# A change to a kernel

A Trainium2 kernel in raw Bass. Each change is traced through the code before it is run; then its result is given, and at the end why.

## The inputs

From the reference program:

~~~python
kernel_name = 'mk_seq_preln_d1_jaxref_r4_f59a8b'
~~~

The reference program's inputs, by name, type and shape:

~~~text
L0_attn_inputs: float32 [2, 1024, 1024]
L0_attn_conv_w: float32 [3, 1024, 768]
L0_attn_conv_b: float32 [768]
L0_attn_wq: float32 [256, 16, 64]
L0_attn_bq: float32 [16, 64]
L0_attn_wk: float32 [256, 16, 64]
L0_attn_bk: float32 [16, 64]
L0_attn_wv: float32 [256, 16, 64]
L0_attn_bv: float32 [16, 64]
L0_attn_wo: float32 [16, 64, 256]
L0_attn_bo: float32 [256]
L0_attn_proj_w: float32 [256, 1024]
L0_attn_proj_b: float32 [1024]
L0_ffn_W_base: float32 [1024, 1024]
L0_ffn_b_base: float32 [1024]
L0_ffn_lora_A: float32 [16, 8, 1024]
L0_ffn_lora_B: float32 [16, 1024, 8]
L0_ffn_router_W: float32 [16, 1024]
L0_ffn_router_b: float32 [16]
L0_ffn_domain_prior: float32 [16]
L0_ffn_active: int32 [4]
~~~

## The kernel

This version passes the check below. Parts that the changes do not touch are left out, as marked.

~~~python
import math
from contextlib import ExitStack
import concourse.bass as bass
from concourse import mybir
F32 = mybir.dt.float32
F32R = mybir.dt.float32r
I32 = mybir.dt.int32
ALU = mybir.AluOpType
ACT = mybir.ActivationFunctionType
AX_X = mybir.AxisListType.X
P = 128
N, L, DM = 2, 1024, 1024
W, H, DH = 256, 16, 64
TOK = N * L
DC = DM // P
MC = 3 * W // P
WC = W // P
LT = L // P
QUADS = L // 4
QT = N * QUADS
NV = 4
EPS = 1e-5
HW_ = H * DH
GB = 2
GT = GB * P
BANK = 512
E_TOT, E_ACT, RANK = 16, 4, 8
ER = E_ACT * RANK
PRIOR_EPS = 1e-12
LORA_SCALE = 16.0 / 8.0
MASKED = -1e30
def wait(eng, sem, count):
    if isinstance(count, int) and count <= 0:
        return
    eng.wait_ge(sem, count)
class Space:
    def __init__(self, nc, ctx, prefix):
        self.nc, self.ctx, self.prefix = nc, ctx, prefix
    def sb(self, name, shape, dtype=F32):
        return self.ctx.enter_context(self.nc.sbuf_tensor(f"{self.prefix}_{name}", shape, dtype))
    def ps(self, name, shape):
        return self.ctx.enter_context(self.nc.psum_tensor(f"{self.prefix}_{name}", shape, F32))
    def sem(self, name):
        return self.ctx.enter_context(self.nc.semaphore(f"{self.prefix}_{name}"))
def three_pass(pe, out, w_hi, w_lo, x_hi, x_lo, first, last):
    pe.matmul(out, w_hi, x_hi, start=first, stop=False)
    pe.matmul(out, w_hi, x_lo, start=False, stop=False)
    return pe.matmul(out, w_lo, x_hi, start=False, stop=last)
def size_of(shape):
    return -(-4 * math.prod(shape[1:]) // 32) * 32
def place(nc, offset, tensors):
    out = []
    for name, shape, dtype in tensors:
        out.append(nc.alloc_sbuf_tensor_at(name, shape, dtype, offset=offset))
        offset += size_of(shape)
    return out
def stepped(t, offset, *dims):
    whole = t[:]
    return bass.AP(whole.tensor, whole.offset + offset, [whole.ap[0], *dims])
def network(nc, ident, x, conv_w, conv_b, wq, wk, wv, wo, pw, bq, bk, bv, bo, pb, w_base, b_base, lora_a, lora_b, router_w, router_b,
            prior, active, c_dram, m_dram, x1, out):
    DUOS = MC // 2
    NP4 = DC // 2
    NA = N * DUOS * NP4
    NK = MC * NP4
    AW, RR, WR, ST = 4, 3, 2, 4
    DVE_SCALES = (2, 5, LT - 1)
    ROW = 4 * (QUADS + 1) - 1
    P0, P1, P2, P3 = 0, QUADS + 1, 2 * (QUADS + 1), 3 * (QUADS + 1)
    O0, O1, O2, O3 = 0, 1, 2, 3
    C_A, C_B = -1.0 / 6.0, 1.0 / 12.0
    EARLY = 4
    TURN_AT = {4: (0, 1), 5: (2, 3), 6: (4, 5), 7: (6, 7)}
    LAST = MC - 1
    def act_scaled(n, j):
        return LT + j + 1 - len(DVE_SCALES) if n else sum(i not in DVE_SCALES for i in range(j + 1))
    NG = TOK // GT
    NP = H // 2
    NJ = NP * NG
    UN = 2 * GB
    OC = HW_ // P
    VT = GB * HW_ // BANK
    YT = GB * DM // BANK
    SC, NRM, TR, PV, OT, AO = 2, 3, 4, 5, 5, 6
    HEAD = 3
    def v_unit(g, i):
        n = i - 3
        return n if g < NG and 0 <= n < VT else None
    def y_unit(g, i):
        e, n = (g - 1, 0) if i == NP - 1 else (g - 2, i + 1)
        return (e, n) if 0 <= e < NG and n < YT else None
    def vcols(n):
        return n % 2, slice(n // 2 * BANK, (n // 2 + 1) * BANK)
    def ycols(n):
        return n // 2, slice(n % 2 * BANK, (n % 2 + 1) * BANK)
    TT = TOK // P
    Z = ER + E_ACT
    WZ = Z + DM
    NB = 3
    COLS = ((0, 354), (354, 708), (708, WZ))
    OFF = (Z, 0, 0)
    OUT = tuple((lo + off - Z, hi - Z) for (lo, hi), off in zip(COLS, OFF))
    KB = 3 * ER + 2
    XS = 4
    with ExitStack() as ctx:
        sp = Space(nc, ctx, "net")
        CHUNK = size_of([P, NV, QT])
        base = nc.sbuf_base
        XH = base
        XL = XH + size_of([P, DC * N * ROW])
        RAW = XL + DC * CHUNK
        WEIGHTS = RAW + size_of([P, RR, 2, 5, P])
        MZ = WEIGHTS + 2 * size_of([P, WR, 2, NV, P])
        SH = MZ + size_of([P, 2, QT])
        WQK = size_of([P, 2, WC, HW_])
        CY = SH + 2 * WQK
        sp.sb("arena", [P, (CY - base + 2 * size_of([P, MC, GT])) // 4])
        bqk_c, bv_c, bcb_c, mhalf = sp.sb("bqk_c", [P, 2, OC]), sp.sb("bv_c", [P, OC]), sp.sb("bcb_c", [P, WC + MC]), sp.sb("mhalf", [P, 1])
        bo_c, cb_c = bcb_c[:, 0:WC], bcb_c[:, WC:WC + MC]
        xT, = place(nc, XH, (("xT", [P, DC * N * ROW], F32),))
        x_hi, = place(nc, XH, (("x_hi", [P, DC, NV, QT], F32R),))
        xn, = place(nc, XL, (("xn", [P, N, LT, DM], F32),))
        u, = place(nc, XL, (("u", [P, DC, NV, QT], F32),))
        x_lo, = place(nc, XL, (("x_lo", [P, DC, NV, QT], F32R),))
        raw, w_hi, w_lo, scratch = place(nc, RAW, (("raw", [P, RR, 5, 2, P], F32), ("w_hi", [P, WR, NV, 2, P], F32R),
                                                   ("w_lo", [P, WR, NV, 2, P], F32R), ("scratch", [P, 2, QT], F32)))
        cyz, = place(nc, RAW, (("cyz", [P, TOK // P, 4, P // 4], F32),))
        maz, = place(nc, MZ, (("maz", [P, 2, QT], F32),))
        wa, = place(nc, WEIGHTS, (("wa", [P, AW, 2, 2, 2, P], F32),))
        ua, = place(nc, SH, (("ua", [P, DC, 2, QT], F32),))
        stage, cstats, cmv, cvareps, crstd, cshift = place(nc, CY, (
            ("stage", [P, ST, 2, QUADS], F32), ("cstats", [P, 2, 6], F32), ("cmv", [P, N, LT, 2], F32), ("cvareps", [P, N, LT], F32),
            ("crstd", [P, N, LT], F32), ("cshift", [P, N, LT], F32)))
        cya, maa = place(nc, CY, (("cya", [P, TOK // P, 4, P // 4], F32), ("maa", [P, 2, QT], F32)))
        cy = [cya] * LAST + [cyz]
        ma = [maa] * LAST + [maz]
        wqk_hi, wqk_lo, c_raw, c0_hi = place(nc, SH, (("wqk_hi", [P, 2, WC, HW_], F32R), ("wqk_lo", [P, 2, WC, HW_], F32R),
                                                      ("c_raw", [P, MC, GT], F32), ("c0_hi", [P, MC, GT], F32R)))
        wqk_raw, = place(nc, SH + WQK, (("wqk_raw", [P, 2, WC, HW_], F32),))
        c_lo, qf, kf = place(nc, XH, (("c_lo", [P, 2, MC, GT], F32R), ("qf", [P, 2, GT], F32), ("kf", [P, 2, GT], F32)))
        pr, pT, mask, negmax, rsum, rrec, ba_c, a_raw, r_raw, act_sb, lbias, logp, lsum, stats, mv, vareps, rstd, logit, fnegmax, expl, esum, erec, alpha, az = \
            place(nc, XL, (
                ("pr", [P, 4, UN, P], F32), ("pT", [P, 2, GB, 2 * P], F32), ("mask", [P, P], F32), ("negmax", [P, 2, UN], F32),
                ("rsum", [P, 2, UN], F32), ("rrec", [P, 4, UN], F32), ("ba_c", [P, WC], F32),
                ("a_raw", [P, DC, ER], F32), ("r_raw", [P, E_ACT, DC], F32), ("act_sb", [1, E_ACT], I32), ("lbias", [P, 2, E_ACT], F32),
                ("logp", [P, E_ACT], F32), ("lsum", [P, E_ACT], F32), ("stats", [P, 2, 2, 6], F32), ("mv", [P, 2, 2], F32),
                ("vareps", [P, 2, 1], F32), ("rstd", [P, 2, 1], F32), ("logit", [P, E_ACT], F32), ("fnegmax", [P, 1], F32),
                ("expl", [P, E_ACT], F32), ("esum", [P, 1], F32), ("erec", [P, 1], F32), ("alpha", [P, E_ACT], F32), ("az", [P, ER], F32)))
        wv_hi, wv_lo = place(nc, XH + 2 * CHUNK, (("wv_hi", [P, WC, HW_], F32R), ("wv_lo", [P, WC, HW_], F32R)))
        wv_raw, = place(nc, XH + 3 * CHUNK, (("wv_raw", [P, WC, HW_], F32),))
        vf, a_hi, a_lo, oT_hi, oT_lo = place(nc, XL + 2 * CHUNK, (
            ("vf", [P, GB, HW_], F32), ("a_hi", [P, WC, GT], F32R), ("a_lo", [P, WC, GT], F32R),
            ("oT_hi", [P, 2, GT], F32R), ("oT_lo", [P, 2, GT], F32R)))
        wo_hi, wo_lo = place(nc, XH + 4 * CHUNK, (("wo_hi", [P, OC, W], F32R), ("wo_lo", [P, OC, W], F32R)))
        wo_raw, = place(nc, XH + 5 * CHUNK, (("wo_raw", [P, OC, W], F32),))
        pw_hi, pw_lo = place(nc, XL + 4 * CHUNK, (("pw_hi", [P, WC, DM], F32R), ("pw_lo", [P, WC, DM], F32R)))
        pw_raw, = place(nc, XL + 5 * CHUNK, (("pw_raw", [P, WC, DM], F32),))
        xr, c1_hi, azs, azsT = place(nc, XH + 6 * CHUNK, (
            ("xr", [P, GB, DM], F32), ("c1_hi", [P, MC, GT], F32R), ("azs", [P, 2, KB], F32R), ("azsT", [KB, 2, P], F32R)))
        pb_r, x1t_0, x1t_1, fxn_0 = place(nc, XL + 6 * CHUNK, (("pb_r", [P, DM], F32), ("x1t_0", [P, DM], F32), ("x1t_1", [P, DM], F32),
                                                               ("fxn_0", [P, DM], F32)))
        c_hi = (c0_hi, c1_hi)
        fw_lo, = place(nc, RAW, (("fw_lo", [P, DC, WZ], F32R),))
        fw_raw, = place(nc, RAW, (("fw_raw", [P, DC, WZ], F32),))
        fw_hi, x1t_2, x1t_3 = place(nc, SH, (("fw_hi", [P, DC, WZ], F32R), ("x1t_2", [P, DM], F32), ("x1t_3", [P, DM], F32)))
        x1t = (x1t_0, x1t_1, x1t_2, x1t_3)
        fxn_1, = place(nc, XL, (("fxn_1", [P, DM], F32),))
        fxn = (fxn_0, fxn_1)
        xT_hi, xT_lo = place(nc, XH + 2 * CHUNK, (("xT_hi", [P, 2, DC, P], F32R), ("xT_lo", [P, 2, DC, P], F32R)))
        y, = place(nc, XL + 2 * CHUNK, (("y", [P, 2, DM], F32),))
        b_raw, b_hi, b_lo, b_stack = place(nc, XH, (("b_raw", [ER + 1, DM], F32), ("b_hi", [ER + 1, DM], F32R), ("b_lo", [ER + 1, DM], F32R),
                                                    ("b_stack", [KB, DM], F32R)))
        psum = sp.ps("psum", [P, 8, BANK])
# ... lines 174 to 182 left out
        yp = (tuple(psum[:, b] for b in (1, 2, 4)), tuple(psum[:, b] for b in (5, 6, 3)))
        x_loaded = [[sp.sem(f"x_loaded{n}_{j}") for j in range(LT)] for n in range(N)]
        wa_loaded = [sp.sem(f"wa_loaded{i}") for i in range(AW)]
        raw_loaded = [sp.sem(f"raw_loaded{i}") for i in range(RR)]
# ... lines 187 to 206 left out
        def turned(n, j):
            i = 2 * (j % 4) if n == 0 else 2 * (j % 2)
            return psum[:, i:i + 2]
        def duo_acc(d, mi):
            return psum[:, 4 + 2 * (d % 2) + mi]
        def pair(c, n, first, second):
            row = (N * c + n) * ROW
            return stepped(xT, row + first, (second - first, 2), (1, QUADS))
        def both(c, first, second):
            return stepped(xT, N * c * ROW + first, (second - first, 2), (ROW, N), (1, QUADS))
        def by_plane(t):
            return t.rearrange("p (b i k) -> p b k i", k=4, i=32)
        def planes_of(t):
            return t.rearrange("p (b k i) -> p b k i", k=4, i=32)
        def is_step(jj):
            return 0 <= jj < NJ
        @block.sync
        def _(sync):
            def load_x(n, j):
                sync.dma_start(xn[:, n, j], x[n, j * P:(j + 1) * P, :]).then_inc(x_loaded[n][j], 16)
            def load_wa(a):
                q, p = a // NP4 % DUOS, a % NP4
                wait(sync, s["a_done"], a - AW + 1)
                sync.dma_start(wa[:, a % AW], conv_w[2 * q:2 * q + 2, p, :, 1:3].rearrange("m p t c f -> p m t c f")).then_inc(wa_loaded[a % AW], 16)
            def store_m(d, mi):
                i, n, q = 2 * d + mi, d // DUOS, d % DUOS
                sync.wait_ge(s["a_evac"], i + 1)
                sync.dma_start(m_dram[2 * q + mi, :, :, n * QUADS:(n + 1) * QUADS], stage[:, i % ST]).then_inc(a_stored[i % ST], 16)
            def load_raw(k):
                m, p = k // NP4, k % NP4
                wait(sync, s["w_lo_ready"], k - RR + 1)
                sync.dma_start(raw[:, k % RR, 0:3], conv_w[m, p]).then_inc(raw_loaded[k % RR], 16)
            def load_m(m):
                sync.dma_start(ma[m][:], m_dram[m]).then_inc(s["ma_loaded"], 16)
            def store_c(m):
                sync.wait_ge(s["cy_ready"], m + 1)
                sync.dma_start(c_dram[m], cy[m][:].rearrange("p n k i -> p (n k i)")).then_inc(s["c_stored"], 16)
            def load_c(g):
                sync.dma_start(c_raw[:], c_dram[:, :, GT * g:GT * (g + 1)].rearrange("m p l -> p m l")).then_inc(s["c_loaded"], 16)
            def first_slot(a):
                if a + AW < NA:
                    load_wa(a + AW)
                if a % NP4 == 0 and a:
                    store_m(a // NP4 - 1, 0)
                    store_m(a // NP4 - 1, 1)
                if a >= NA - RR - 4 and a < NA - 4:
                    load_raw(a - (NA - RR - 4))
# ... lines 254 to 282 left out
            def x_rows(t, g):
                return t[GT * g:GT * (g + 1), :].rearrange("(k p) d -> p k d", p=P)
            def load_tile(t):
                sync.wait_ge(s["x1_stored"], 16 * (t // GB + 1))
                sync.dma_start(x1t[t % XS][:], x1[t * P:(t + 1) * P]).then_inc(f_loaded[t % XS], 16)
            def attention_step(g, i):
# ... lines 289 to 327 left out
                if (g, i) == (9, 0):
                    sync.wait_ge(s["b_split_lo"], 1)
                    sync.wait_ge(s["sc_done"], NJ)
                    for part, r0, r1, at in ((b_hi, 0, ER, 0), (b_hi, 0, ER, ER), (b_lo, 0, ER, 2 * ER),
                                             (b_hi, ER, ER + 1, 3 * ER), (b_lo, ER, ER + 1, 3 * ER + 1)):
                        sync.dma_start(b_stack[at:at + r1 - r0, :].bitcast(F32), part[r0:r1, :].bitcast(F32)).then_inc(s["b_stacked"], 16)
            for j in range(LT):
                load_x(0, j)
            for a in range(AW):
                load_wa(a)
            for j in range(LT):
                load_x(1, j)
            sync.dma_start(cb_c[:], conv_b).then_inc(s["bias_loaded"], 16)
# ... lines 341 to 354 left out
        def _(pool):
            def power(n, j):
                pool.wait_ge(s["var_ready"], LT * n + j + 1)
                pool.tensor_tensor(crstd[:, n, j:j + 1], cvareps[:, n, j:j + 1], mhalf[:], ALU.pow).then_inc(s["rstd_ready"], 1)
            def mix(k):
                r = raw[:, k % RR]
                pool.wait_ge(s["pre_ready"], k + 1)
                pool.tensor_tensor(r[:, 2:5:2], r[:, 1:4:2], r[:, 2:5:2], ALU.add).then_inc(s["ef_ready"], 1)
            def c_low(g, h):
                m = slice(3 * h, 3 * h + 3)
                pool.wait_ge(s["c_hi_ready"], 2 * (g - 1) + h + 1)
                wait(pool, s["qk_done"], NP * (g - 1))
                wait(pool, s["v_done"], VT * (g - 1))
                pool.tensor_tensor(c_lo[:, g % 2, m], c_raw[:, m], c_hi[g % 2][:, m], ALU.subtract).then_inc(s["c_lo_ready"], 1)
            def tile_power(t):
                pool.wait_ge(s["fvar_ready"], t + 1)
                pool.tensor_tensor(rstd[:, t % 2], vareps[:, t % 2], mhalf[:], ALU.pow).then_inc(s["frstd_ready"], 1)
# ... lines 372 to 389 left out
            for n in range(N):
                for j in range(LT):
                    power(n, j)
            for k in range(NK):
# ... lines 394 to 403 left out
            def store(t):
                pool.wait_ge(s["y_ready"], NB * (t + 1))
                pool.dma_start(out[t * P:(t + 1) * P], y[:, t % 2]).then_inc(y_stored[t % 2], 16)
# ... lines 407 to 413 left out
        def _(act):
            def scale(n, j):
                act.wait_ge(s["shift_ready"], act_scaled(n, j))
                act.activation(xn[:, n, j], xn[:, n, j], ACT.Identity, bias=cshift[:, n, j:j + 1], scale=crstd[:, n, j:j + 1]).then_inc(s["xn_act"], 1)
            def tile_out(n, j):
                act.wait_ge(s["transposed"], LT * n + j + 1)
                planes = stepped(xT, n * ROW + 32 * j, (N * ROW, DC), (QUADS + 1, 4), (1, 32))
                act.activation(planes, turned(n, j).rearrange("p b (c t k) -> p (b c) k t", k=4, t=32), ACT.Copy).then_inc(s["xT_ready"], 1)
            def first_out(d):
                act.wait_ge(s["a_done"], NP4 * (d + 1))
                for mi in range(2):
                    i = 2 * d + mi
                    wait(act, a_stored[i % ST], 16 * (i // ST))
                    act.activation(stage[:, i % ST].rearrange("p v i -> p (v i)"), duo_acc(d, mi), ACT.Copy).then_inc(s["a_evac"], 1)
            def high_input(c):
                act.wait_ge(s["u_ready"], c + 1)
                act.activation(x_hi[:, c], u[:, c], ACT.Copy).then_inc(s["x_hi_ready"], 1)
            def pre_scale(k):
                r = raw[:, k % RR]
                act.wait_ge(raw_loaded[k % RR], 16 * (k // RR + 1))
                act.activation(r[:, 3], r[:, 1], ACT.Copy, scale=0.5)
                act.activation(r[:, 4], r[:, 2], ACT.Copy, scale=2.0).then_inc(s["pre_ready"], 1)
            def high_weight(k):
                act.wait_ge(s["mix_ready"], k + 1)
                if k < WR:
                    act.wait_ge(s["a_done"], NA - AW + k + 1)
                else:
                    act.wait_ge(s["unit_done"], k - WR + 1)
                act.activation(w_hi[:, k % WR], raw[:, k % RR, 1:5], ACT.Copy).then_inc(s["w_hi_ready"], 1)
            def evacuate(m):
# ... lines 444 to 449 left out
                if m == LAST:
                    act.wait_ge(s["w_lo_ready"], NK)
                else:
                    wait(act, s["c_stored"], 16 * m)
                a = acc[m % 2]
# ... lines 455 to 457 left out
            def conv_slot(k):
# ... lines 459 to 464 left out
                if k + 2 < NK:
                    pre_scale(k + 2)
                if k in (10, 14):
                    i = (k - 10) // 4
                    act.wait_ge(s["qk_w_loaded"], 16 * 2)
                    act.activation(wqk_hi[:, i], wqk_raw[:, i], ACT.Copy).then_inc(s["qk_w_hi_ready"], 1)
                if k == NK - 1:
                    high_values()
                    act.wait_ge(s["early_loaded"], 16 * 5)
                    act.activation(c0_hi[:, 0:LAST], c_raw[:, 0:LAST], ACT.Copy).then_inc(s["c0_hi_ready"], 1)
            def last_c():
                act.wait_ge(s["head_ready"], 1)
                act.activation(c0_hi[:, LAST], cyz[:, 0:GB].rearrange("p b k i -> p (b k i)"), ACT.Copy).then_inc(s["c5_hi_ready"], 1)
            def attention_step(g, i):
                J = NP * g + i
                jj = J - OT
                if is_step(jj):
                    act.wait_ge(s["o_done"], jj + 1)
                    wait(act, s["a_step"], jj - 1)
                    act.activation(oT_hi[:, jj % 2], op.rearrange("p b t -> p (b t)"), ACT.Copy).then_inc(s["oT_hi_ready"], 1)
                jj = J - TR
                if is_step(jj):
                    act.wait_ge(s["pT_done"], jj + 1)
                    wait(act, s["o_done"], jj - 1)
                    act.activation(pT[:, jj % 2].rearrange("p b t -> p (b t)"), ptp, ACT.Copy).then_inc(s["pT_ready"], 1)
                jj = J - SC
                if is_step(jj):
                    act.wait_ge(s["max_ready"], jj + 1)
                    wait(act, s["rrec_ready"], jj - 1)
                    for un in range(UN):
                        e = act.activation(pr[:, jj % 4, un], pr[:, jj % 4, un], ACT.Exp, bias=negmax[:, jj % 2, un:un + 1], scale=-1.0,
                                           accum_out=rsum[:, jj % 2, un:un + 1])
                    e.then_inc(s["exp_ready"], 1)
                if is_step(J):
                    act.wait_ge(s["qk_done"], J + 1)
                    wait(act, s["sc_done"], J - 1)
                    act.activation(qf[:, J % 2], qkp[:, 0], ACT.Identity, bias=bqk_c[:, 0, i:i + 1])
                    act.activation(kf[:, J % 2], qkp[:, 1], ACT.Identity, bias=bqk_c[:, 1, i:i + 1]).then_inc(s["qk_ready"], 1)
                if g + 1 < NG and i in (3, 4):
                    m = slice(3 * (i - 3), 3 * (i - 3) + 3)
                    act.wait_ge(s["c_loaded"], 16 * (g + 1))
                    act.activation(c_hi[(g + 1) % 2][:, m], c_raw[:, m], ACT.Copy).then_inc(s["c_hi_ready"], 1)
                n = v_unit(g, i)
                if n is not None:
                    k, cols = vcols(n)
                    act.wait_ge(s["v_done"], VT * g + n + 1)
                    act.activation(vf[:, k, cols], vy[n % 2], ACT.Copy).then_inc(s["v_ready"], 1)
                if i == 5 and 0 <= g - 1 < NG:
                    act.wait_ge(s["a_step"], NP * g)
                    wait(act, s["yy_done"], YT * (g - 1))
                    for d in range(WC):
                        a = act.activation(by_plane(a_hi[:, d]), planes_of(ap_[:, d]), ACT.Identity, bias=ba_c[:, d:d + 1])
                    a.then_inc(s["a_hi_ready"], 1)
                if (g, i) == (0, 4):
                    act.wait_ge(s["wo_loaded"], 16)
                    for k in range(2):
                        act.activation(wo_hi[:, 4 * k:4 * k + 4], wo_raw[:, 4 * k:4 * k + 4], ACT.Copy).then_inc(s["wo_hi_ready"], 1)
                if (g, i) in ((1, 1), (1, 2)):
                    act.wait_ge(s["pw_loaded"], 16)
                    act.activation(pw_hi[:, i - 1], pw_raw[:, i - 1], ACT.Copy).then_inc(s["pw_hi_ready"], 1)
            def high_values():
                act.wait_ge(s["wv_loaded"], 16)
                for k in range(WC):
                    act.activation(wv_hi[:, k], wv_raw[:, k], ACT.Copy).then_inc(s["wv_hi_ready"], 1)
            def high_dense(c):
                act.wait_ge(s["qk_done"], NJ)
                act.wait_ge(s["fw_loaded"], 16 * DC)
                act.activation(fw_hi[:, c, Z:WZ], fw_raw[:, c, Z:WZ], ACT.Copy).then_inc(s["fw_hi_ready"], 1)
            def tile_xT(t):
                for h in range(2):
                    act.wait_ge(s["fturned"], 2 * t + h + 1)
                    if h == 0:
                        wait(act, s["y_done"], NB * (t - 1))
                    act.activation(xT_hi[:, t % 2, 4 * h:4 * h + 4].rearrange("p c t -> p (c t)"), tp[h], ACT.Copy).then_inc(s["xT_hi_ready"], 1)
            def drain_step(J):
                if J == NJ:
                    high_dense(0)
                if J == NJ + 1:
                    high_dense(1)
                if J == NJ + 2:
                    act.wait_ge(s["az_loaded"], 32 * E_ACT)
                    act.activation(fw_hi[:, :, 0:ER], a_raw[:], ACT.Copy)
                    act.activation(fw_hi[:, :, ER:Z], r_raw[:].rearrange("p e c -> p c e"), ACT.Copy).then_inc(s["az_split_hi"], 1)
                    high_dense(2)
                    high_dense(3)
                if J == NJ + 3:
                    high_dense(4)
                    tile_xT(0)
                if J == NJ + 4:
                    high_dense(5)
                    high_dense(6)
                    high_dense(7)
                if J == NJ + 5:
                    act.wait_ge(s["logp_in"], 1)
                    act.activation(logp[:], lbias[:, 1], ACT.Ln).then_inc(s["logp_ready"], 1)
                if J == NJ + 6:
                    act.wait_ge(s["b_loaded"], 16 * (E_ACT + 1))
                    act.activation(b_hi[:], b_raw[:], ACT.Copy).then_inc(s["b_split_hi"], 1)
            for j in range(LT):
                if j not in DVE_SCALES:
                    scale(0, j)
                if j:
                    tile_out(0, j - 1)
            tile_out(0, LT - 1)
            first_out(0)
            for j in range(3):
                scale(1, j)
            tile_out(1, 0)
            tile_out(1, 1)
            for j in range(3, 6):
                scale(1, j)
            tile_out(1, 2)
            tile_out(1, 3)
            for j in range(6, LT):
                scale(1, j)
            for j in range(4, LT):
                tile_out(1, j)
            first_out(1)
            first_out(2)
            for c in range(3):
                high_input(c)
            first_out(3)
            for c in range(3, 5):
                high_input(c)
            first_out(4)
            high_input(5)
            pre_scale(0)
            pre_scale(1)
            high_weight(0)
            high_input(6)
            first_out(5)
            for k in range(NK):
                conv_slot(k)
            evacuate(LAST)
            attention_step(0, 0)
            attention_step(0, 1)
            last_c()
            attention_step(0, 2)
            for J in range(HEAD, NJ):
                attention_step(J // NP, J % NP)
            for J in range(NJ, NJ + NP):
                attention_step(J // NP, J % NP)
                drain_step(J)
            for t in range(TT):
                act.wait_ge(s["fmax_ready"], t + 1)
                act.activation(expl[:], logit[:], ACT.Exp, bias=fnegmax[:], accum_out=esum[:]).then_inc(s["fexp_ready"], 1)
                act.wait_ge(s["azT_done"], t + 1)
                wait(act, s["y_done"], NB * (t - 1))
                act.activation(azsT[:, t % 2], yp[1 - t % 2][0][0:KB, 0:P], ACT.Copy).then_inc(s["azsT_ready"], 1)
                if t + 1 < TT:
                    tile_xT(t + 1)
        @block.vector
        def _(dve):
            def statistics(n, j):
                k = LT * n + j
                dve.wait_ge(x_loaded[n][j], 16)
                wait(dve, s["mv_done"], k)
                dve.bn_stats(cstats[:, 0], xn[:, n, j, 0:DM // 2])
                dve.bn_stats(cstats[:, 1], xn[:, n, j, DM // 2:DM]).then_inc(s["stats_done"], 1)
                dve.wait_ge(s["stats_done"], k + 1)
                dve.bn_aggr(cmv[:, n, j], cstats[:]).then_inc(s["mv_done"], 1)
                dve.wait_ge(s["mv_done"], k + 1)
                dve.tensor_scalar(cvareps[:, n, j:j + 1], cmv[:, n, j, 1:2], EPS, None, ALU.add).then_inc(s["var_ready"], 1)
            def finish(n, j):
                dve.wait_ge(s["rstd_ready"], LT * n + j + 1)
                if n == 0 and j in DVE_SCALES:
                    dve.tensor_scalar(xn[:, n, j], xn[:, n, j], cmv[:, n, j, 0:1], crstd[:, n, j:j + 1], ALU.subtract, ALU.mult).then_inc(s["xn_dve"], 1)
                else:
                    dve.scalar_tensor_tensor(cshift[:, n, j:j + 1], cmv[:, n, j, 0:1], -1.0, crstd[:, n, j:j + 1], ALU.mult, ALU.mult).then_inc(s["shift_ready"], 1)
            def first_inputs(n, c):
                cols = slice(n * QUADS, (n + 1) * QUADS)
                for i in range(c, c + 2):
                    dve.scalar_tensor_tensor(ua[:, i, :, cols], pair(i, n, P2, P1), -5.0, pair(i, n, P0 + 1, P3), ALU.mult, ALU.add).then_inc(s["ua_part"], 1)
                for i in range(c, c + 2):
                    dve.wait_ge(s["ua_part"], DC * n + i + 1)
                    dve.scalar_tensor_tensor(ua[:, i, :, cols], pair(i, n, P0, P3 - 1), 4.0, ua[:, i, :, cols], ALU.mult, ALU.add).then_inc(s["ua_ready"], 1)
            def inputs_of(n, c, step):
                cols = slice(n * QUADS, (n + 1) * QUADS)
                half = slice(c % 2 * QUADS, (c % 2 + 1) * QUADS)
                dve.scalar_tensor_tensor(scratch[:, :, half], pair(c, n, P0, P1), -4.0, pair(c, n, P2, P3), ALU.mult, ALU.add)
                dve.tensor_tensor(u[:, c, 0:2, cols], pair(c, n, P2, P3), pair(c, n, P0, P1), ALU.subtract).then_inc(s["pair_ready"], 1)
                dve.wait_ge(s["pair_ready"], 2 * step - 1)
                dve.scalar_tensor_tensor(u[:, c, 2, cols], u[:, c, 0, cols], 2.0, u[:, c, 1, cols], ALU.mult, ALU.add)
                dve.scalar_tensor_tensor(u[:, c, 3, cols], u[:, c, 0, cols], -2.0, u[:, c, 1, cols], ALU.mult, ALU.add).then_inc(s["pair_ready"], 1)
                dve.wait_ge(s["pair_ready"], 2 * step)
                dve.tensor_tensor(u[:, c, 0, cols], scratch[:, 1, half], scratch[:, 0, half], ALU.add)
                return dve.tensor_tensor(u[:, c, 1, cols], scratch[:, 1, half], scratch[:, 0, half], ALU.subtract)
            def inputs(c):
                step = EARLY + c + 1
                if c < EARLY:
                    inputs_of(1, c, step).then_inc(s["u_ready"], 1)
                    return
                wait(dve, s["u_ready"], c)
                for n in range(N):
                    cols = slice(n * QUADS, (n + 1) * QUADS)
                    dve.scalar_tensor_tensor(scratch[:, :, cols], pair(c, n, P0, P1), -4.0, pair(c, n, P2, P3), ALU.mult, ALU.add)
                dve.tensor_tensor(u[:, c, 0:2].rearrange("p v (n i) -> p v n i", n=N), both(c, P2, P3), both(c, P0, P1), ALU.subtract).then_inc(s["pair_ready"], 1)
                dve.wait_ge(s["pair_ready"], 2 * step - 1)
                dve.scalar_tensor_tensor(u[:, c, 2], u[:, c, 0], 2.0, u[:, c, 1], ALU.mult, ALU.add)
                dve.scalar_tensor_tensor(u[:, c, 3], u[:, c, 0], -2.0, u[:, c, 1], ALU.mult, ALU.add).then_inc(s["pair_ready"], 1)
                dve.wait_ge(s["pair_ready"], 2 * step)
                dve.tensor_tensor(u[:, c, 0], scratch[:, 1], scratch[:, 0], ALU.add)
                dve.tensor_tensor(u[:, c, 1], scratch[:, 1], scratch[:, 0], ALU.subtract).then_inc(s["u_ready"], 1)
            def low_input(c):
                dve.wait_ge(s["x_hi_ready"], c + 1)
                dve.tensor_tensor(x_lo[:, c], u[:, c], x_hi[:, c], ALU.subtract).then_inc(s["x_lo_ready"], 1)
            def mix(k):
                r = raw[:, k % RR]
                tap = r[:, 0:1].to_broadcast([P, 2, 2, P])
                dve.wait_ge(s["ef_ready"], k + 1)
                dve.tensor_tensor(r[:, 1:4:2], r[:, 2:5:2], tap, ALU.add)
                dve.tensor_tensor(r[:, 2:5:2], r[:, 2:5:2], tap, ALU.subtract).then_inc(s["mix_ready"], 1)
            def low_weight(k):
                dve.wait_ge(s["w_hi_ready"], k + 1)
                if k < WR:
                    dve.wait_ge(s["a_done"], NA - WR + k + 1)
                dve.tensor_tensor(w_lo[:, k % WR], raw[:, k % RR, 1:5], w_hi[:, k % WR], ALU.subtract).then_inc(s["w_lo_ready"], 1)
            def halves(m):
                a, o = acc[m % 2], cy[m]
                b2, b4 = (a[:, v].rearrange("p (b i) -> p b i", i=32) for v in (M2, M4))
                dve.wait_ge(s["t_ready"], 2 * m + 1)
                dve.scalar_tensor_tensor(o[:, :, O0], b2, C_A, o[:, :, O1], ALU.mult, ALU.add)
                dve.scalar_tensor_tensor(o[:, :, O1], b2, -C_A, o[:, :, O1], ALU.mult, ALU.add)
                dve.wait_ge(s["t_ready"], 2 * m + 2)
                dve.scalar_tensor_tensor(o[:, :, O2], b4, C_B, o[:, :, O3], ALU.mult, ALU.add)
                dve.scalar_tensor_tensor(o[:, :, O3], b4, -C_B, o[:, :, O3], ALU.mult, ALU.add).then_inc(s["halved"], 1)
            def sums(m, lo, hi):
                o = cy[m][:, lo:hi]
                m5, m0 = (ma[m][:, v].rearrange("p (b i) -> p b i", i=32)[:, lo:hi] for v in range(2))
                dve.wait_ge(s["halved"], m + 1)
                dve.wait_ge(s["ma_loaded"], 16 * (m + 1))
                dve.scalar_tensor_tensor(m0, m0, 0.25, o[:, :, O2], ALU.mult, ALU.add)
                dve.tensor_tensor(m5, m5, o[:, :, O1], ALU.add)
                dve.scalar_tensor_tensor(o[:, :, O2], o[:, :, O2], 4.0, o[:, :, O0], ALU.mult, ALU.add)
                return dve.scalar_tensor_tensor(o[:, :, O1], o[:, :, O3], 2.0, o[:, :, O1], ALU.mult, ALU.add)
            def ends(m, lo, hi):
                o = cy[m][:, lo:hi]
                m5, m0 = (ma[m][:, v].rearrange("p (b i) -> p b i", i=32)[:, lo:hi] for v in range(2))
                dve.tensor_tensor(o[:, :, O0], o[:, :, O0], m0, ALU.add)
                return dve.scalar_tensor_tensor(o[:, :, O3], o[:, :, O3], 8.0, m5, ALU.mult, ALU.add)
# ... lines 705 to 722 left out
            def attention_step(g, i):
                J = NP * g + i
# ... lines 725 to 766 left out
            def tile_statistics(t):
                par = t % 2
                dve.wait_ge(f_loaded[t % XS], 16 * (t // XS + 1))
                wait(dve, s["fmv_done"], t - 1)
                dve.bn_stats(stats[:, par, 0], x1t[t % XS][:, 0:DM // 2])
                dve.bn_stats(stats[:, par, 1], x1t[t % XS][:, DM // 2:DM]).then_inc(s["fstats_done"], 1)
            def variance(t):
                par = t % 2
                dve.wait_ge(s["fstats_done"], t + 1)
                dve.bn_aggr(mv[:, par], stats[:, par]).then_inc(s["fmv_done"], 1)
                dve.wait_ge(s["fmv_done"], t + 1)
                dve.tensor_scalar(vareps[:, par], mv[:, par, 1:2], EPS, None, ALU.add).then_inc(s["fvar_ready"], 1)
            def tile_scale(t):
                par = t % 2
                dve.wait_ge(s["frstd_ready"], t + 1)
                wait(dve, s["fturned"], 2 * (t - 1))
                if t == 1:
                    dve.wait_ge(s["pT_done"], NJ)
                dve.tensor_scalar(fxn[par][:], x1t[t % XS][:], mv[:, par, 0:1], rstd[:, par], ALU.subtract, ALU.mult).then_inc(s["fxn_ready"], 1)
            def low_xT(t):
                for h in range(2):
                    dve.wait_ge(s["xT_hi_ready"], 2 * t + h + 1)
                    dve.tensor_tensor(xT_lo[:, t % 2, 4 * h:4 * h + 4].rearrange("p c t -> p (c t)"), tp[h],
                                      xT_hi[:, t % 2, 4 * h:4 * h + 4].rearrange("p c t -> p (c t)"), ALU.subtract).then_inc(s["xT_lo_ready"], 1)
            def gate(t):
                par = t % 2
                zp = yp[par][0]
                dve.wait_ge(s["z_done"], t + 1)
                wait(dve, s["fexp_ready"], t)
                dve.tensor_tensor(logit[:], zp[:, ER:Z], lsum[:], ALU.add).then_inc(s["logit_ready"], 1)
                if t + 1 < TT:
                    variance(t + 1)
                dve.wait_ge(s["logit_ready"], t + 1)
                dve.tensor_reduce(fnegmax[:], logit[:], AX_X, ALU.max, negate=True).then_inc(s["fmax_ready"], 1)
                dve.wait_ge(s["fexp_ready"], t + 1)
                dve.reciprocal(erec[:], esum[:]).then_inc(s["rec_ready"], 1)
                dve.wait_ge(s["rec_ready"], t + 1)
                dve.tensor_scalar(alpha[:], expl[:], erec[:], LORA_SCALE, ALU.mult, ALU.mult).then_inc(s["alpha_ready"], 1)
                dve.wait_ge(s["alpha_ready"], t + 1)
                dve.tensor_tensor(az[:].rearrange("p (e r) -> p e r", r=RANK), zp[:, 0:ER].rearrange("p (e r) -> p e r", r=RANK),
                                  alpha[:].unsqueeze(2).to_broadcast([P, E_ACT, RANK]), ALU.mult).then_inc(s["az_ready"], 1)
                dve.wait_ge(s["az_ready"], t + 1)
                wait(dve, s["azT_done"], t - 1)
                dve.tensor_copy(azs[:, par, 0:ER], az[:]).then_inc(s["azs_hi_ready"], 1)
                dve.tensor_copy(azs[:, par, 2 * ER:3 * ER], az[:])
                dve.wait_ge(s["azs_hi_ready"], t + 1)
                dve.tensor_tensor(azs[:, par, ER:2 * ER], az[:], azs[:, par, 0:ER], ALU.subtract).then_inc(s["azs_ready"], 1)
            def tile_outputs(t, b):
                dve.wait_ge(s["y_done"], NB * t + b + 1)
                if b == 0:
                    wait(dve, y_stored[t % 2], 16 * (t // 2))
                lo, hi = OUT[b]
                dve.tensor_tensor(y[:, t % 2, lo:hi], yp[t % 2][b][:, OFF[b]:OFF[b] + hi - lo], x1t[t % XS][:, lo:hi], ALU.add).then_inc(s["y_ready"], 1)
            def low_dense(c):
                dve.wait_ge(s["fw_hi_ready"], c + 1)
                dve.tensor_tensor(fw_lo[:, c, Z:WZ], fw_raw[:, c, Z:WZ], fw_hi[:, c, Z:WZ], ALU.subtract).then_inc(s["fw_lo_ready"], 1)
            def drain_step(J):
                if J == NJ - 16:
                    tile_statistics(0)
                if J == NJ - 15:
                    variance(0)
                if J == NJ - 13:
                    tile_scale(0)
                    dve.memset(azs[:, :, 3 * ER:KB].bitcast(F32), 1.0).then_inc(s["ones_ready"], 1)
                    dve.wait_ge(s["lbias_loaded"], 32 * E_ACT)
                    dve.tensor_scalar(lbias[:, 1], lbias[:, 1], PRIOR_EPS, None, ALU.add).then_inc(s["logp_in"], 1)
                if J == NJ:
                    low_dense(0)
                if J == NJ + 1:
                    low_dense(1)
                if J == NJ + 2:
                    dve.wait_ge(s["az_split_hi"], 1)
                    dve.tensor_tensor(fw_lo[:, :, 0:ER], a_raw[:], fw_hi[:, :, 0:ER], ALU.subtract)
                    dve.tensor_tensor(fw_lo[:, :, ER:Z], r_raw[:].rearrange("p e c -> p c e"), fw_hi[:, :, ER:Z], ALU.subtract).then_inc(s["az_split_lo"], 1)
                    low_dense(2)
                    low_dense(3)
                if J == NJ + 3:
                    low_dense(4)
                    low_xT(0)
                if J == NJ + 4:
                    low_dense(5)
                    low_dense(6)
                    low_dense(7)
                if J == NJ + 5:
                    dve.wait_ge(s["logp_ready"], 1)
                    dve.tensor_tensor(lsum[:], logp[:], lbias[:, 0], ALU.add).then_inc(s["lsum_ready"], 1)
                if J == NJ + 6:
                    dve.wait_ge(s["b_split_hi"], 1)
                    dve.tensor_tensor(b_lo[:], b_raw[:], b_hi[:], ALU.subtract).then_inc(s["b_split_lo"], 1)
            dve.memset(stepped(xT, P0 + QUADS, (ROW, DC * N), (1, 1)), 0.0)
            dve.memset(stepped(xT, P3 - 1, (ROW, DC * N), (1, 1)), 0.0).then_inc(s["pads_ready"], 1)
            for j in range(LT):
                statistics(0, j)
                if j:
                    finish(0, j - 1)
            finish(0, LT - 1)
            dve.wait_ge(s["pads_ready"], 1)
            dve.wait_ge(s["xT_ready"], LT)
            for c in range(0, DC, 2):
                first_inputs(0, c)
            for j in range(LT):
                statistics(1, j)
                if j:
                    finish(1, j - 1)
            finish(1, LT - 1)
            for c in range(EARLY):
                inputs_of(0, c, c + 1)
            dve.wait_ge(s["xT_ready"], N * LT)
            for c in range(0, DC, 2):
                first_inputs(1, c)
            for c in range(DC):
                if c == DC - 2:
                    mix(0)
                    mix(1)
                inputs(c)
                if c:
                    low_input(c - 1)
                if c == DC - 2:
                    low_weight(0)
            for k in range(NK):
                conv_slot(k)
            for k in range(WC):
                dve.wait_ge(s["wv_hi_ready"], k + 1)
                dve.tensor_tensor(wv_lo[:, k], wv_raw[:, k], wv_hi[:, k], ALU.subtract).then_inc(s["wv_lo_ready"], 1)
            dve.wait_ge(s["unit_done"], NP4 * LAST + 1)
            dve.wait_ge(s["c0_hi_ready"], 1)
            dve.tensor_tensor(c_lo[:, 0, 0:LAST], c_raw[:, 0:LAST], c0_hi[:, 0:LAST], ALU.subtract).then_inc(s["c0_lo_ready"], 1)
            halves(LAST)
            sums(LAST, 0, GB).then_inc(s["add_done"], 1)
            dve.wait_ge(s["add_done"], 1)
            ends(LAST, 0, GB).then_inc(s["head_ready"], 1)
            dve.wait_ge(s["c5_hi_ready"], 1)
            dve.tensor_tensor(c_lo[:, 0, LAST], cyz[:, 0:GB].rearrange("p b k i -> p (b k i)"), c0_hi[:, LAST], ALU.subtract).then_inc(s["c5_lo_ready"], 1)
            dve.wait_ge(s["mask_ready"], 4)
            for J in range(HEAD):
                attention_step(0, J)
            sums(LAST, GB, TOK // P).then_inc(s["add_done"], 1)
            dve.wait_ge(s["add_done"], 2)
            ends(LAST, GB, TOK // P).then_inc(s["cy_ready"], 1)
            for J in range(HEAD, NJ + NP - 1):
                attention_step(J // NP, J % NP)
                drain_step(J)
            tile_statistics(1)
            dve.wait_ge(s["lsum_ready"], 1)
            gate(0)
            for J in range(NJ + NP - 1, NJ + NP + 3):
                attention_step(J // NP, J % NP)
            for t in range(TT):
                if t:
                    if t + 1 < TT:
                        tile_statistics(t + 1)
                    gate(t)
                if t + 1 < TT:
                    tile_scale(t + 1)
                    low_xT(t + 1)
                for b in range(NB):
                    tile_outputs(t, b)
        @block.tensor
        def _(pe):
            def normalised(n, j):
                if n == 0:
                    wait(pe, s["xn_dve"], j + 1 - act_scaled(0, j))
                pe.wait_ge(s["xn_act"], act_scaled(n, j))
            def transpose_tile(n, j):
                normalised(n, j)
                wait(pe, s["xT_ready"], j - 3 if n == 0 else LT + j - 1)
                for c in range(DC):
                    t = pe.transpose(turned(n, j)[:, c // 4, (c % 4) * P:(c % 4 + 1) * P], xn[:, n, j, c * P:(c + 1) * P], ident[:])
                t.then_inc(s["transposed"], 1)
            def first_unit(a):
                n, p, d = a // (DUOS * NP4), a % NP4, a // NP4
                pe.wait_ge(wa_loaded[a % AW], 16 * (a // AW + 1))
                if p == 0:
                    if d == 0:
                        pe.wait_ge(s["xT_ready"], LT)
                    wait(pe, s["a_evac"], 2 * (d - 1))
                for c in range(2 * p, 2 * p + 2):
                    pe.wait_ge(s["ua_ready"], DC * n + c + 1)
                    for mi in range(2):
                        for v in range(2):
                            mm = pe.matmul(duo_acc(d, mi)[:, v * QUADS:(v + 1) * QUADS], wa[:, a % AW, mi, 1 - v, c % 2],
                                           ua[:, c, v, n * QUADS:(n + 1) * QUADS], start=c == 0 and v == 0, stop=c == DC - 1,
                                           skip_group_check=True)
                mm.then_inc(s["a_done"], 1)
            def split_unit(k):
                m, p = k // NP4, k % NP4
                pe.wait_ge(s["w_lo_ready"], k + 1)
                if p == 0:
                    if m == 1:
                        pe.wait_ge(s["a_evac"], N * MC)
                    wait(pe, s["halved"], m - 1)
                for c in range(2 * p, 2 * p + 2):
                    if m == 0:
                        pe.wait_ge(s["x_lo_ready"], c + 1)
                    for v in range(NV):
                        mm = three_pass(pe, acc[m % 2][:, v, :], w_hi[:, k % WR, v, c % 2], w_lo[:, k % WR, v, c % 2],
                                        x_hi[:, c, v], x_lo[:, c, v], c == 0, c == DC - 1)
                mm.then_inc(s["unit_done"], 1)
            def setup_bias():
                pe.wait_ge(s["wo_loaded"], 16)
                for d in range(WC):
                    for c in range(OC):
                        mm = pe.matmul(ap_[:, 0, d:d + 1], wo_raw[:, c, d * P:(d + 1) * P], bv_c[:, c:c + 1], start=(c == 0), stop=(c == OC - 1))
                mm.then_inc(s["bvo_done"], 1)
            def values(g, n):
                if g == 0 and n == 0:
                    pe.wait_ge(s["halved"], MC)
# ... lines 974 to 987 left out
            def projection(e, n):
# ... lines 989 to 994 left out
                elif e + 1 < NG:
                    pe.wait_ge(s["v_ready"], VT * (e + 1) + n + 3)
                else:
                    pe.wait_ge(s["x1_ready"], YT * (e - 1) + n + 3)
                k, cols = ycols(n)
# ... lines 1000 to 1003 left out
            def attention_step(g, i):
                J = NP * g + i
# ... lines 1006 to 1016 left out
                if is_step(jj):
# ... lines 1018 to 1020 left out
                    if j in (0, NP // 2):
                        pe.wait_ge(s["v_ready"], VT * (jj // NP) + (2 if j == 0 else VT))
                    for b in range(GB):
                        for h in range(2):
# ... lines 1025 to 1071 left out
            def tile_transposes(t):
                pe.wait_ge(s["fxn_ready"], t + 1)
                for h in range(2):
                    if t == 0:
                        pe.wait_ge(s["qk_ready" if h == 0 else "x1_ready"], NJ if h == 0 else YT * (NG - 1))
                    if t == 1 and h == 1:
                        pe.wait_ge(s["x1_ready"], YT * NG)
                    wait(pe, s["xT_lo_ready"], 2 * (t - 1) + h + 1)
                    for c in range(4 * h, 4 * h + 4):
                        tr = pe.transpose(tp[h][:, (c % 4) * P:(c % 4 + 1) * P], fxn[t % 2][:, c * P:(c + 1) * P], ident[:])
                    tr.then_inc(s["fturned"], 1)
            def dense(t, b):
# ... lines 1084 to 1100 left out
                if b == 0:
                    mm.then_inc(s["z_done"], 1)
            for j in range(LT):
                transpose_tile(0, j)
            for a in range(NA):
                first_unit(a)
                for j in TURN_AT.get(a, ()):
                    transpose_tile(1, j)
            for k in range(NK):
# ... lines 1110 to 1139 left out
def program(nc, x, conv_w, conv_b, wq, wk, wv, wo, pw, bq, bk, bv, bo, pb, w_base, b_base, lora_a, lora_b, router_w, router_b,
            prior, active, c_dram, m_dram, x1_dram, out):
    with nc.sbuf_tensor("ident", [P, P], F32) as ident:
        with nc.semaphore("ident_zero") as ident_zero, nc.semaphore("ident_ready") as ident_ready, nc.Block() as block:
            @block.gpsimd
            def _(pool):
                pool.memset(ident[:], 0.0).then_inc(ident_zero, 1)
                pool.wait_ge(ident_zero, 1)
                pool.affine_select(out=ident[:], in_=ident[:], compare_op=ALU.not_equal, fill=1.0, base=0,
                                   pattern=[[-1, P]], channel_multiplier=1).then_inc(ident_ready, 1)
                pool.wait_ge(ident_ready, 1)
# ... lines 1151 to 1153 left out
def kernel(**inputs):
# ... lines 1155 to 1178 left out
    for name, a in laid_out.items():
        a = np.ascontiguousarray(a)
        arrays[f"in_{name}"] = a
        args.append(nc.dram_tensor(f"in_{name}", a.shape, mybir.dt.from_np(a.dtype), kind="ExternalInput").ap())
    c_dram = nc.dram_tensor("c_scratch", (MC, P, TOK), F32, kind="Internal").ap()
    m_dram = nc.dram_tensor("m_scratch", (MC, P, 2, N * L // 4), F32, kind="Internal").ap()
    x1_dram = nc.dram_tensor("x1_scratch", (N, L, DM), F32, kind="Internal").ap()
    out = nc.dram_tensor("out_0", (N, L, DM), F32, kind="ExternalOutput").ap()
# ... lines 1187 to 1189 left out
~~~

## The check

Each version is built for the chip and then run in the instruction-level simulator with its race detector on. The run must end, and the outputs must be finite and agree with the reference within bounds. A version can fail by a data race, a semaphore race, a deadlock, NaN or inf, wrong values, a read of memory that it has not written, or a refusal by the build. The simulator fills memory that was never written with NaN and refuses most reads of bytes that still belong to an earlier tile. The race detector takes semaphore waits and drains, with what follows from them, as order. Queue order serves between TensorE's matmuls and transposes, except in the row-tile case below; on another engine it does not order a compute instruction's write after an earlier compute instruction's read, whatever the distance. It also counts as data races, when nothing orders them, two engines on one PSUM bank and 32-partition quadrant, reads included; two matmuls from different row tiles of one tiling mode into one bank and quadrant; and two Pool instructions in which different Q7 cores both read or both write the same 16 partitions, the cores being counted from each operand's start partition. A wait on an engine's compute instruction covers its earlier compute instructions. Most reads of SBUF or PSUM bytes last written under another tensor's name are refused, padding included.

## Change 1, to the kernel above

~~~diff
--- before.py
+++ after.py
@@ -69,8 +69,8 @@
     P0, P1, P2, P3 = 0, QUADS + 1, 2 * (QUADS + 1), 3 * (QUADS + 1)
     O0, O1, O2, O3 = 0, 1, 2, 3
     C_A, C_B = -1.0 / 6.0, 1.0 / 12.0
-    EARLY = 4
-    TURN_AT = {4: (0, 1), 5: (2, 3), 6: (4, 5), 7: (6, 7)}
+    EARLY = 5
+    TURN_AT = {3: (0, 1), 4: (2, 3), 5: (4, 5), 6: (6, 7)}
     LAST = MC - 1
     def act_scaled(n, j):
         return LT + j + 1 - len(DVE_SCALES) if n else sum(i not in DVE_SCALES for i in range(j + 1))
@@ -566,16 +566,16 @@
                 if j:
                     tile_out(0, j - 1)
             tile_out(0, LT - 1)
-            first_out(0)
             for j in range(3):
                 scale(1, j)
             tile_out(1, 0)
             tile_out(1, 1)
-            for j in range(3, 6):
+            for j in range(3, 5):
                 scale(1, j)
+            first_out(0)
             tile_out(1, 2)
             tile_out(1, 3)
-            for j in range(6, LT):
+            for j in range(5, LT):
                 scale(1, j)
             for j in range(4, LT):
                 tile_out(1, j)
@@ -586,10 +586,10 @@
             first_out(3)
             for c in range(3, 5):
                 high_input(c)
+            pre_scale(0)
+            pre_scale(1)
             first_out(4)
             high_input(5)
-            pre_scale(0)
-            pre_scale(1)
             high_weight(0)
             high_input(6)
             first_out(5)
~~~

### Trace

1. The diff, hunk by hunk.
 - `EARLY` 4→5: one more `inputs_of(0, c, c+1)` on Vector before the xT_ready 16 wait. Touches `u[:, 4]`, `scratch`, `pair_ready` and `u_ready`.
 - `TURN_AT`: transposes of n=1 come after units 3, 4, 5, 6 instead of 4 to 7. Touches `turned(1, j)` (banks 0-3), `transposed` and `xT_ready`.
 - ACT: `first_out(0)` moves behind `tile_out(1, 1)` and scales 3 and 4; `scale(1, 5)` comes after `tile_out(1, 3)`.
 - ACT: `pre_scale(0)` and `pre_scale(1)` move ahead of `first_out(4)`.

2. Facts for `EARLY`. Vector's body runs `finish(1, LT - 1)`, then `for c in range(EARLY): inputs_of(0, c, c + 1)`, and only then `dve.wait_ge(s["xT_ready"], N * LT)`. The trips are now c=0..4. `inputs_of(0, c, ..)` writes `u[:, c, 0:4, 0:256]`.

3. Placement. `xn` and `u` both start at XL. One `xn[:, n, j]` row is 1024·4 = 4096 bytes, so `xn[:, 0]` takes XL+0..32767 and `xn[:, 1, 0]` starts at XL+32768. One `u[:, c]` is 4·512·4 = 8192 bytes. The blocks `u[:, 0]` to `u[:, 3]` of the old trips c=0..3 end at byte 32767, exactly inside `xn[:, 0]`. Trip c=4 starts at 32768. v=0 and v=1 lie on `xn[:, 1, 0]` (offsets 32768 and 34816, 1024 bytes each), v=2 and v=3 on `xn[:, 1, 1]`.

4. Is the write of `u[:, 4]` ordered after the last uses of `xn[:, 1, 0:2]`? Those uses are ACT `scale(1, 0)` and `scale(1, 1)`, in place, and the PE transposes `xn[:, n, j, c * P:(c + 1) * P]`. Vector's waits before trip 4:
 - `xT_ready` ≥ 8, met by `tile_out(0, 7)`, which ACT issues before `scale(1, 0)`;
 - `x_loaded[n][j]`, loads that wait on nothing later;
 - `stats_done`, `mv_done`, `pads_ready`, `ua_part` and `pair_ready`, all Vector's own;
 - `rstd_ready` ≥ 16, from Pool's `power`, which waits only for `var_ready`, again Vector's.
 None comes from `xn_act` 6 or 7, or from `transposed` 9 or 10. The wait that would cover them, `xT_ready` ≥ 16, stands after the loop. The question stays open as a fault: the engines are independent, and the Trainium skill's overview says unsynchronised access to the same memory is a real hazard.

5. Does the earlier `TURN_AT` supply the order? It moves tiles 0 and 1 behind unit 3, so in time they probably end before Vector reaches trip 4. That is timing only; no semaphore carries it to Vector.

6. Counts and scratch with EARLY=5. Early trips give `pair_ready` 10; `inputs(0)` has step 6 and waits 11, which agrees. Trip 4 reads scratch half 0, and `inputs_of(1, 0)` writes half 0 next. Between them `first_inputs(1, ..)` waits `ua_part` ≥ 9 and up, met by later Vector instructions, so those reads are covered. For c=5, `wait(dve, s["u_ready"], c)` at 5 covers c=4's reads.

7. Can PE and ACT deadlock in the new order?
 - Tiles (1,0),(1,1) need `xn_act` 6, 7 and `xT_ready` 7, 8; ACT has done scales 0..2.
 - `tile_out(1, 1)` needs `transposed` 10, given after unit 3. `first_out(0)` needs `a_done` 4, already reached.
 - (1,2),(1,3) need `xn_act` 8, 9 and `xT_ready` 9, 10: scale 3 precedes `first_out(0)`.
 - (1,4) needs `xn_act` 10 and `xT_ready` 11; (1,5) needs 11 and 12, from `scale(1, 5)` and `tile_out(1, 3)`.
 - (1,6),(1,7) need `xn_act` 12, 13 and `xT_ready` 13, 14, after unit 6. All are reachable.
 - Unit 8 needs `a_evac` 2, from `first_out(0)`, which waits on nothing later. No cycle.

8. Banks. `duo_acc(0)` uses banks 4, 5; `duo_acc(1)` 6, 7; `turned(1, j)` 0..3. Delayed `first_out(0)` reads 4, 5 while unit 4 writes 6, 7. Unit 8 returns to 4, 5 behind `a_evac` ≥ 2. Closed.

9. `pre_scale(0/1)` ahead of `first_out(4)`. `load_raw(0)` and `load_raw(1)` come in `first_slot(17)` and `(18)`, whose `load_wa` needs `a_done` 18 and 19. Unit 18 is duo 4, which needs `a_evac` 6 from `first_out(2)`. `store_m(3, ..)` at slot 16 needs `a_evac` 8 from `first_out(3)`, which ACT issues earlier. No circle. `raw[3:5]` is consumed through `pre_ready`, whose count order is unchanged.

10. Weighing. One fault remains: Vector writes `u[:, 4]` at columns 0..255 over `xn[:, 1, 0]` and `xn[:, 1, 1]`, unordered with ACT's scales and PE's transposes. The missing order holds on every schedule. A stale or renamed read, or wrong values, would need Vector to overtake the transposes, which the timing makes unlikely. The forecast is a data race reported on those SBUF bytes.

Verdict before the run: it fails with a data race (chance of passing: 4 in 100).

### Result

The version failed with a data race.

~~~text
RaceCondition: Single-core race (core 0)
WRITE(u_73) without proper synchronization with prior op READ(xn_72) which is PE instruction #97, but this WRITE is only synchronized with PE instructions through #64.
Prior Instruction I-4753 :  PE Matmult wait:S[net_xT_ready]>=7 out=[dt.float32@net_psum_set:[[4096, 128], [1, 128]]] in=[dt.float32@ident_set:[[128, 128], [1, 128]], dt.float32@xn_72_set+8192:[[16384, 128], [1, 128]]] start_tensor_calc=True stop_tensor_calc=True is_transpose=True tile_size=(128, 128) tile_position=(0, 0) 
Current Instruction I-2800 : DVE TensorTensor out=[dt.float32@u_73_set+8192:[[16384, 128], [512, 2], [1, 256]]] in=[dt.float32@xT_70_set+8730:[[16432, 128], [257, 2], [1, 256]], dt.float32@xT_70_set+8216:[[16432, 128], [257, 2], [1, 256]]] op=AluOpType.subtract  update:S[net_pair_ready]++1
~~~

## Trying a fix

Step 4 found this fault. The write of `u_73_set+8192` is trip 4's `u[:, 4, 0:2]`; PE #97, waiting `net_xT_ready` ≥ 7, is the first transpose of tile (1, 0). `EARLY = 5` set it off. Trip 4 needs `xT_ready` ≥ 10 first.

~~~diff
--- before.py
+++ after.py
@@ -871,4 +871,6 @@
             finish(1, LT - 1)
             for c in range(EARLY):
+                if c == LT // 2:
+                    dve.wait_ge(s["xT_ready"], LT + 2)
                 inputs_of(0, c, c + 1)
             dve.wait_ge(s["xT_ready"], N * LT)
~~~

`tile_out(1, 1)` raises `xT_ready` to 10 after `transposed` reaches 10, so both tiles' transposes, and the scales they waited for, precede trip 4. The new wait could deadlock, but everything before `tile_out(1, 1)` needs from Vector only `ua_ready` 8 and the finished statistics, both earlier in Vector's program. Trip 4 ends before `xn[:, 1, 2]`. The remaining risk is a second fault among the moved ACT calls. Chance of passing: 92 in 100.

The patched version passed the check.

The run confirms that `xT_ready` ≥ 10 orders trip 4 and that no second fault shows in the simulator; the patched version was not run on a chip. It cures the fault. It gives up starting trip 4 before `tile_out(1, 1)` ends. By the code, going back to `EARLY = 4` would also remove this fault, at the price of the extra early trip; that version, with the other lines moved, was not run. The moved `TURN_AT` and ACT lines passed only together, so none is proven alone.

## Why change 1 failed

The deciding rule comes from the check's text: semaphore waits and drains, with what follows from them, order one engine's write after another's read, and likely timing does not. Before the change, `EARLY = 4` kept the early writes inside `xn[:, 0]`, and the wait for `xT_ready` ≥ 16 stood before any write of `u[:, 4]`.

The Trainium skill's overview page also calls unsynchronised access to the same memory a real hazard, so a chip is exposed. Whether Vector would actually overtake PE there is not run.

The trace in hindsight. Steps 3 and 4 decided it, and the message settles the question left open in step 4. Step 5 rightly refused timing as order.

The counts in steps 6 to 8 hold.

Step 9 rests on the left-out Sync loop that calls `first_slot`. The patched version keeps `EARLY = 5` and the moved `TURN_AT`, `first_out` and `pre_scale` lines and passes, which supports steps 6 to 9 in the simulator.

To carry over. When a constant lets a loop write more of a buffer placed over another tensor, compute the range of new bytes, find whose data lies there, and check that the waits before that trip, with what follows from them, cover its last reads and writes on every engine.
